# A change to a kernel

A Trainium2 kernel in raw Bass. Each change is traced through the code before it is run; then its result is given, and at the end why.

## The inputs

From the reference program:

~~~python
kernel_name = 'mk_adaln_d1_jaxref_r8_2d99ca'
_drawn_inputs = setup_inputs
def setup_inputs(seed: int=0):
    np.random.seed(seed)
    _w = jnp.asarray
    def _L0_attn_setup():
        import jax, jax.numpy as jnp
        import numpy as np
        B, S, D = (2, 256, 128)
        H = 16
        DK = 128
        DV = 128
        EPS = 1e-05
        key = jax.random.key(seed)
        k1, k2, k3, k4 = jax.random.split(key, 4)
        x = jax.random.normal(k1, (B, S, D), dtype=jnp.float32)
        Wq = jax.random.normal(k2, (DK, D), dtype=jnp.float32) * 0.02
        Wk = jax.random.normal(k3, (DK, D), dtype=jnp.float32) * 0.02
        Wv = jax.random.normal(k4, (DV, D), dtype=jnp.float32) * 0.02
        return {'x': x, 'Wq': Wq, 'Wk': Wk, 'Wv': Wv}
    _L0_attn_in = _L0_attn_setup()
    def _L0_ffn_setup():
        import jax, jax.numpy as jnp
        import numpy as np
        B, S, D, H, E, K = (2, 256, 128, 256, 8, 2)
        key = jax.random.key(seed)
        ks = jax.random.split(key, 8)
        s_in = 1.0 / np.sqrt(D)
        s_hid = 1.0 / np.sqrt(H)
        return {'x': jax.random.normal(ks[0], (B, S, D), dtype=jnp.float32), 'w1': jax.random.normal(ks[1], (E, D, H), dtype=jnp.float32) * s_in, 'b1': jax.random.normal(ks[2], (E, H), dtype=jnp.float32) * 0.01, 'w2': jax.random.normal(ks[3], (E, D, H), dtype=jnp.float32) * s_in, 'b2': jax.random.normal(ks[4], (E, H), dtype=jnp.float32) * 0.01, 'w3': jax.random.normal(ks[5], (E, H, D), dtype=jnp.float32) * s_hid, 'b3': jax.random.normal(ks[6], (E, D), dtype=jnp.float32) * 0.01, 'gate_w': jax.random.normal(ks[7], (D, E), dtype=jnp.float32) * s_in}
    _L0_ffn_in = _L0_ffn_setup()
    _L0_c = _w((lambda *s: np.random.randn(*s).astype(np.float32) * 0.05)(16, 128))
    _L0_wmod = _w((lambda *s: np.random.randn(*s).astype(np.float32) * 0.05)(128, 6 * 128) * 128 ** (-0.5))
    _d = {'L0_attn_x': _L0_attn_in['x'], 'L0_attn_Wq': _L0_attn_in['Wq'], 'L0_attn_Wk': _L0_attn_in['Wk'], 'L0_attn_Wv': _L0_attn_in['Wv'], 'L0_ffn_w1': _L0_ffn_in['w1'], 'L0_ffn_b1': _L0_ffn_in['b1'], 'L0_ffn_w2': _L0_ffn_in['w2'], 'L0_ffn_b2': _L0_ffn_in['b2'], 'L0_ffn_w3': _L0_ffn_in['w3'], 'L0_ffn_b3': _L0_ffn_in['b3'], 'L0_ffn_gate_w': _L0_ffn_in['gate_w'], 'L0_c': _L0_c, 'L0_wmod': _L0_wmod}
    _x0 = _d['L0_attn_x']
    _d['L0_attn_x'] = jax.random.normal(jax.random.fold_in(jax.random.key(seed), 1), (16, 512, 128), dtype=_x0.dtype)
    del _x0
    return _d
def setup_inputs(seed=0):
    import zlib
    import numpy as np
    out = dict(_drawn_inputs(seed))
    spreads = {}
    factors = {'L0_attn_Wq': 8.0,
     'L0_attn_Wk': 8.0,
     'L0_attn_Wv': 8.0,
     'L0_ffn_b1': 50.381,
     'L0_ffn_b2': 53.035,
     'L0_ffn_b3': 30.673}
    for name, (base, spread) in spreads.items():
        noise = np.random.default_rng([zlib.crc32(name.encode()), seed]).standard_normal(out[name].shape)
        drawn = base * np.exp(spread * noise) if base else spread * noise
        out[name] = jnp.asarray(drawn.astype(out[name].dtype))
    for name, factor in factors.items():
        out[name] = (out[name] * factor).astype(out[name].dtype)
    return out
~~~

## The kernel

This version passes the check below. Parts that the changes do not touch are left out, as marked.

~~~python
from contextlib import ExitStack
import numpy as np
import concourse.bass as bass
from concourse import mybir
F32 = mybir.dt.float32
BF16 = mybir.dt.bfloat16
F32R = mybir.dt.float32r
U32 = mybir.dt.uint32
I32 = mybir.dt.int32
ALU = mybir.AluOpType
ACT = mybir.ActivationFunctionType
AX_X = mybir.AxisListType.X
P = 128
NB, S, D = 16, 512, 128
HEADS, DK = 16, 8
G = D // DK
TOK = S // HEADS
PARTS = 3
Q_SLOTS = ((0, 3, 0), (3, 2, 1), (5, 1, 2))
K_SLOTS = (0, 3), (3, 2), (5, 1)
ROWS = 6 * DK
HALF = 64
N8 = HEADS // 2
# ... lines 24 to 26 left out
LOADS = 2 * len(Q_SLOTS)
MOVES = 2
PAIR = 2 * TOK
MCOLS = 32
BUFS = 3
TT = S // P
# ... lines 33 to 35 left out
GROUPS = ((0, 12), (12, 16))
BLK = 512
BT = BLK // P
BLOCKS = [((last - first) * S * 2 + E * (BLK - 1)) // BLK for first, last in GROUPS]
CAPS = [(last - first) * S + BLK for first, last in GROUPS]
# ... lines 41 to 44 left out
IDLE_TOKEN = 2 * NB * S
# ... lines 46 to 51 left out
DMA = 16
FRONT = ("x_turn", "q", "k", "v")
def misc_uses(b):
    uses = [
        (1, "max_rows", b - 1, 1), (5, "h_turn", b - 3, 0), (7, "logits", b - 3, 0), (12, "pos", b - 3, 0), (8, "mean", b - 2, 0),
        (9, "max_rows", b, 0), (10, "var", b - 2, 0), (15, "z_turn", b - 2, 0),
    ]
    uses += [(q, what, b + 2, 0) for q, what in ((3, "x_turn"), (4, "q"), (6, "k"), (11, "v"))]
# ... lines 60 to 66 stand in the diff
    return sorted(u for u in uses if 0 <= u[2] < NB)
def misc_table():
    order = [("x_turn", 0, 0), ("q", 0, 0), ("k", 0, 0), ("v", 0, 0)]
    for b in range(NB + 1):
        order += [u[1:] for u in misc_uses(b)]
    order += [
        ("pos", 13, 0), ("z_turn", 14, 0), ("h_turn", 14, 0), ("logits", 14, 0), ("mean", 15, 0), ("pos", 14, 0),
        ("var", 15, 0), ("z_turn", 15, 0), ("h_turn", 15, 0), ("logits", 15, 0), ("pos", 15, 0), ("count", 1, 0),
# ... lines 75 to 77 left out
def misc_index(what, b, g=0):
    return MISC[(what, b, g)]
# ... lines 80 to 83 left out
def build(nc, x, wqT, wkT, wvT, w1, b1T, w2, b2T, w3, b3, gate_w, cT, wmod, out):
    ctx = ExitStack()
    with ctx:
        def sb(name, shape, dt=F32):
            return ctx.enter_context(nc.sbuf_tensor(name, shape, dt))
        def sem(name):
# ... lines 90 to 97 stand in the diff
        inv_dram = dram("inv_dram", [2, G, S])
        x2_dram = dram("x2_dram", [NB, S, D])
        mod_dram = dram("mod_dram", [NB, 3 * D])
        b3_dram = dram("b3_dram", [E, PARTS, D], BF16)
        rows_dram = dram("rows_dram", [SPARE + IDLE * BLK, WIDE])
        y2_dram = dram("y2_dram", [IDLE_TOKEN + IDLE * BLK, D])
# ... lines 104 to 108 left out
        before = sb("before", [P, P])
        ones = sb("ones", [P, P])
        ones_bf = sb("ones_bf", [PARTS, P], BF16)
# ... lines 112 to 128 left out
        v_land = sb("v_land", [P, HEADS * 4, DK])
        Vt = sb("Vt", [P, 2, HEADS * 4, 2 * DK])
        probs = sb("probs", [P, 8, S])
        x_in = sb("x_in", [P, TT, D])
        x_stats = sb("x_stats", [P, TT, 6])
        x_mv = sb("x_mv", [P, TT, 2])
        x_ve = sb("x_ve", [P, TT])
        x_rstd = sb("x_rstd", [P, TT])
        x_shift = sb("x_shift", [P, TT])
        x_norm = sb("x_norm", [P, TT, D])
        hT = sb("hT", [P, S])
        q_f = sb("q_f", [P, S])
        k_f = sb("k_f", [P, S])
        v_f = sb("v_f", [P, TT, D])
        q_rest = sb("q_rest", [P, S])
        k_rest = sb("k_rest", [P, S])
        q_parts = sb("q_parts", [P, PARTS, S], BF16)
        k_parts = sb("k_parts", [P, PARTS, S], BF16)
        neg_max = sb("neg_max", [P, 2, 2, MCOLS // 2])
        max_rest = sb("max_rest", [P, 2, MCOLS // 2])
        max_parts = sb("max_parts", [P, 2, PARTS, MCOLS // 2], BF16)
        max_rows = sb("max_rows", [PARTS * MCOLS, P], BF16)
        o_sb = sb("o_sb", [P, 2, S])
# ... lines 152 to 154 left out
        h_back = sb("h_back", [P, S])
        x_back = sb("x_back", [P, TT, D])
        den_inv = sb("den_inv", [P, S])
        attn = sb("attn", [P, S])
        y = sb("y", [P, S])
# ... lines 160 to 169 left out
        z = sb("z", [P, S])
        x2_out = sb("x2_out", [P, TT, D])
        mod_all = sb("mod_all", [P, 2, 3, D])
        f_stats = sb("f_stats", [P, TT, 6])
        f_mv = sb("f_mv", [P, TT, 2])
        f_ve = sb("f_ve", [P, TT])
        f_rstd = sb("f_rstd", [P, TT])
        f_shift = sb("f_shift", [P, TT])
        f_norm = sb("f_norm", [P, TT, D])
        f_scaled = sb("f_scaled", [P, TT, D])
        rows = sb("rows", [P, 2, 2, TT, WIDE])
        h2T = sb("h2T", [P, S])
# ... lines 182 to 213 left out
        with ExitStack() as attention:
            for i in range(BUFS):
                Qt.append(attention.enter_context(nc.sbuf_tensor(f"Qt{i}", [P, N8, S], BF16)))
                Kt.append(attention.enter_context(nc.sbuf_tensor(f"Kt{i}", [P, N8, S], BF16)))
# ... lines 218 to 222 left out
        b3_parts = Kt[1][0:E].rearrange("p n q -> p (n q)")[:, 0:PARTS * D].rearrange("e (i c) -> e i c", i=PARTS)
# ... lines 224 to 227 left out
        b3_in = [sb(f"b3_in{i}", [PARTS, D], BF16) for i in range(RING)]
# ... lines 229 to 238 left out
        bank = [ctx.enter_context(nc.psum_tensor(f"bank{i}", [P, S], F32)) for i in range(8)]
# ... lines 240 to 266 left out
        s_misc_full = sem("s_misc_full")
# ... lines 268 to 272 left out
        s_x_rstd = sem("s_x_rstd")
        s_x_shift = sem("s_x_shift")
        s_x_norm = sem("s_x_norm")
        s_h_stored = sem("s_h_stored")
        s_split_q = [sem(f"s_split_q{i}") for i in range(4)]
        s_split_k = [sem(f"s_split_k{i}") for i in range(4)]
        s_q_stored = sem("s_q_stored")
        s_k_stored = sem("s_k_stored")
        s_v_stored = sem("s_v_stored")
        s_q_landed = sem("s_q_landed")
        s_k_landed = sem("s_k_landed")
        s_v_relaid = sem("s_v_relaid")
        s_v_loaded = sem("s_v_loaded")
        s_a = sem("s_a")
        s_max = sem("s_max")
        s_split_max = [sem(f"s_split_max{i}") for i in range(4)]
        s_max_moved = sem("s_max_moved")
# ... lines 290 to 308 left out
        s_y_shift = sem("s_y_shift")
# ... lines 310 to 317 left out
        s_f_rstd = sem("s_f_rstd")
        s_f_shift = sem("s_f_shift")
        s_f_norm = sem("s_f_norm")
        s_f_scaled = sem("s_f_scaled")
# ... lines 322 to 365 left out
        def has(b, first, last):
            return not isinstance(b, int) or first <= b <= last
# ... lines 368 to 379 left out
        def split(eng, src, rest, parts, done, k):
            eng.tensor_copy(parts[:, 0], src).then_inc(done[0], 1)
            eng.wait_ge(done[0], k + 1)
            eng.tensor_tensor(rest, src, parts[:, 0], ALU.subtract).then_inc(done[1], 1)
# ... lines 384 to 386 left out
            eng.tensor_tensor(parts[:, 2], rest, parts[:, 1], ALU.subtract).then_inc(done[3], 1)
# ... lines 388 to 392 left out
        def _(sp):
# ... lines 394 to 398 left out
            def x_load(b):
                if later(b):
                    wait_apart(sp, s_x_norm, TT * b)
                sp.dma_start(x_in[:], x[b].rearrange("(t p) c -> p t c", p=P)).then_inc(s_x_in, DMA)
            def front_store(b, what):
                if what == "x_turn":
                    wait_apart(sp, s_misc_read, misc_index("x_turn", b) + 1)
# ... lines 406 to 420 stand in the diff
                    sp.wait_ge(s_v_loaded, b * 4 * DMA)
                    sp.dma_start(v_dram.rearrange("(t p) c -> p t c", p=P), v_f[:]).then_inc(s_v_stored, DMA)
            def q_load(b):
                buf = b % BUFS
                if b >= BUFS:
                    sp.wait_ge(s_b, (b - BUFS + 1) * STEPS)
                elif b:
                    sp.wait_ge(s_w_rest, 2)
                sp.wait_ge(s_q_stored, (b + 1) * PARTS * DMA)
                for a in range(2):
# ... lines 431 to 437 stand in the diff
                buf = b % BUFS
                if b >= BUFS:
                    sp.wait_ge(s_b, (b - BUFS + 1) * STEPS)
                elif b == 0:
                    sp.wait_ge(s_clear, 3)
                else:
                    sp.wait_ge(s_clear_odd, 2 * b)
                    sp.wait_ge(s_b3_stored, DMA)
                sp.wait_ge(s_k_stored, (b + 1) * PARTS * DMA)
                for a in range(2):
# ... lines 448 to 454 stand in the diff
                    wait_apart(sp, s_v_relaid, b)
                sp.wait_ge(s_v_stored, (b + 1) * DMA)
                for g in range(4):
                    sp.dma_start(
                        v_land[32 * g:32 * g + TOK].rearrange("p (n i) d -> p n (i d)", n=HEADS),
                        v_dram.rearrange("(n p) (g w) -> g p n w", p=TOK, g=4)[g]).then_inc(s_v_loaded, DMA)
            def back_load(b, par):
# ... lines 462 to 467 left out
                for a in range(2):
                    for i in range(2):
                        row = 32 * (a + 2 * i)
                        sp.dma_start(den[HALF * a:HALF * a + HALF, TOK * i:TOK * i + TOK],
                                     o_dram[par, row + DK].rearrange("j (g s) -> j g s", s=TOK))\
                            .then_inc(s_den, DMA)
                for a in range(2):
                    for i in range(2):
                        row = 32 * (a + 2 * i)
                        sp.dma_start(num[:, 2 * a + i],
                                     o_dram[par, row:row + DK].rearrange("d j (g s) -> g d j s", s=TOK))\
# ... lines 479 to 482 left out
            def inv_load(b, par):
                sp.wait_ge(s_inv_stored, (b + 1) * DMA)
                sp.dma_start(den_inv[:], inv_dram[par].rearrange("(g o) s -> g o s", o=1).broadcast_to([G, DK, S]))\
                   .then_inc(s_back, DMA)
            def x_back_load(b):
                if later(b):
                    wait_apart(sp, s_misc_read, misc_index("z_turn", b - 1) + 1)
                sp.dma_start(x_back[:], x[b].rearrange("(t p) c -> p t c", p=P)).then_inc(s_x_back, DMA)
            def x2_store(b):
                wait_apart(sp, s_misc_read, misc_index("z_turn", b) + 1)
                sp.dma_start(x2_dram[b].rearrange("(t p) c -> p t c", p=P), x2_out[:]).then_inc(s_x2_stored, DMA)
            def mod_load(f):
# ... lines 495 to 498 left out
                sp.dma_start(mod_all[:, f % 2].rearrange("p j c -> p (j c)"), mod_dram[f:f + 1]
                             .broadcast_to([P, 3 * D])).then_inc(s_mod_all[f % 2], DMA)
# ... lines 501 to 511 left out
            def group_ready(g):
                for par in range(2):
                    count = sum(1 for f in range(GROUPS[g][1]) if f % 2 == par)
                    sp.wait_ge(s_scattered[par], 2 * TT * count * DMA)
# ... lines 516 to 529 left out
            def result_load(b):
# ... lines 531 to 535 left out
                sp.dma_start(gb_in[:, b % 2], mod_dram[b:b + 1, 2 * D:3 * D].broadcast_to([P, D]))\
# ... lines 537 to 540 left out
                sp.dma_start(y2_in[:, b % 2].rearrange("p t k c -> p t (k c)"),
                             y2_dram[2 * S * b:2 * S * (b + 1)].rearrange("(t p k) c -> p t (k c)", p=P, k=2))\
                    .then_inc(s_y2_in[b % 2], DMA)
# ... lines 544 to 582 stand in the diff
                    idle_fill(2 * b - 1)
            x_load(0)
            for dst, src in ((w_raw[0], w1), (w_raw[1], w2)):
# ... lines 586 to 592 left out
            front_store(0, "x_turn")
            x_load(1)
            front_store(0, "q")
            front_store(0, "k")
            q_load(0)
            k_load(0)
            front_store(0, "v")
            v_load(0)
# ... lines 601 to 633 left out
        def _(pool):
# ... lines 635 to 665 left out
            def split_q(b):
                wait_apart(pool, s_misc_read, misc_index("q", b) + 1)
                if later(b):
                    wait_apart(pool, s_q_stored, b * PARTS * DMA)
                split(pool, q_f[:], q_rest[:], q_parts, s_split_q, b)
            def split_k(b):
                wait_apart(pool, s_misc_read, misc_index("k", b) + 1)
                if later(b):
                    wait_apart(pool, s_k_stored, b * PARTS * DMA)
                split(pool, k_f[:], k_rest[:], k_parts, s_split_k, b)
            def split_max(b, side):
                n = 2 * b + side
                pool.wait_ge(s_max, (n + 1) * STEPS // 2)
                if n:
                    pool.wait_ge(s_misc_full, misc_index("max_rows", (n - 1) // 2, (n - 1) % 2) + 1)
                split(pool, neg_max[:, side], max_rest[:], max_parts[:].rearrange("p a i n -> p i a n"), s_split_max, n)
            def relay_v(b, par):
                wait_apart(pool, s_v_loaded, (b + 1) * 4 * DMA)
                if later(b, 2):
                    wait_apart(pool, s_pv, (b - 1) * QUADS)
                pool.tensor_copy(Vt[:, par, :, 0:DK], v_land[:]).then_inc(s_v_relaid, 1)
# ... lines 687 to 698 stand in the diff
            def y_normal(b):
                pool.wait_ge(s_y_rstd, b + 1)
                if b:
                    pool.wait_ge(s_z, b)
                pool.tensor_tensor(y_scale[:], mod[:, 2, b:b + 1], y_rstd[:], ALU.mult).then_inc(s_y_scale, 1)
                pool.wait_ge(s_y_scale, b + 1)
                if b:
                    pool.wait_ge(s_misc_full, misc_index("z_turn", b - 1) + 1)
                pool.tensor_scalar(z[:], y[:], y_mean[:], y_scale[:], ALU.subtract, ALU.mult).then_inc(s_z, 1)
            def add_h(b):
                pool.wait_ge(s_back, (b + 1) * 6 * DMA)
                for a in range(2):
                    half = slice(S // 2 * a, S // 2 * (a + 1))
                    pool.tensor_tensor(attn[:, half].rearrange("p (j i s) -> p j i s", j=4, i=2),
                                       num[:, 2 * a:2 * a + 2].rearrange("p i (j s) -> p j i s", s=TOK),
                                       den_inv[:, half].rearrange("p (j i s) -> p j i s", j=4, i=2), ALU.mult)\
# ... lines 715 to 718 left out
                pool.tensor_tensor(y[:], attn[:], h_back[:], ALU.add).then_inc(s_y, 1)
            def front_power(f):
                pool.wait_ge(s_f_ve, f + 1)
# ... lines 722 to 734 stand in the diff
                                   ALU.mult).then_inc(s_f_scaled, 1)
                pool.wait_ge(s_f_scaled, f + 1)
                if f >= 2:
# ... lines 738 to 740 left out
                for k in range(2):
                    pool.tensor_tensor(rows[:, par, k, :, 0:D], f_scaled[:],
                                       mod_all[:, par, 0].unsqueeze(1).broadcast_to([P, TT, D]), ALU.add)\
                        .then_inc(s_h_row, 1)
                tokens(f)
            def tokens(f):
                if f >= NB - 2:
                    pool.wait_ge(s_scattered[f % 2], 2 * TT * (f // 2) * DMA)
                for k in range(2):
                    pool.iota(rows[:, f % 2, k, :, AT_TOKEN].bitcast(I32), [[2 * P, TT]], base=2 * S * f + k,
# ... lines 751 to 757 left out
            def front_hits(f):
# ... lines 759 to 761 left out
                if f:
                    pool.wait_ge(s_misc_full, misc_index("pos", f - 1) + 1)
# ... lines 764 to 789 left out
                                            rows[:, f % 2, k, t], None).then_inc(s_scattered[f % 2], DMA)
            def stage(b, par):
                if has(b, 1, NB):
# ... lines 793 to 798 stand in the diff
                    front_rows(b - 3)
                if b in (1, 2):
                    idle_rows(2 * b - 2)
                if b == 0:
# ... lines 803 to 809 stand in the diff
                    add_h(b - 2)
                if has(b, 1, NB - 3):
# ... lines 812 to 814 left out
                if has(b, 0, NB - 1):
# ... lines 816 to 818 left out
                    split_k(2)
                if has(b, 3, NB):
# ... lines 821 to 829 stand in the diff
                    scatter(b - 3, 0)
            x_power(0)
            pool.wait_ge(s_x_rstd, 1)
# ... lines 833 to 849 left out
            def piece(n):
                steps = {
                    0: lambda: (front_slots(NB - 3), scatter(NB - 3, 0)), 1: lambda: (front_power(NB - 2), scatter(NB - 3, 1)),
                    2: lambda: add_h(NB - 1), 3: lambda: tokens(NB - 2), 5: lambda: front_hits(NB - 2),
                    7: lambda: (front_slots(NB - 2), scatter(NB - 2, 0)), 8: lambda: scatter(NB - 2, 1),
                    9: lambda: y_power(NB - 1), 11: lambda: front_power(NB - 1), 12: lambda: tokens(NB - 1),
# ... lines 856 to 864 left out
        def _(dve):
# ... lines 866 to 870 left out
            def modulation():
# ... lines 872 to 876 left out
                link(dve.tensor_scalar(mod_sign[:], gates, 0.0, 2.0, ALU.is_ge, ALU.mult))
                link(dve.tensor_scalar(mod_sign[:], mod_sign[:], 1.0, None, ALU.subtract))
                link(dve.tensor_tensor(mod_abs[:], mod_sign[:], gates, ALU.mult))
                link(dve.tensor_scalar(mod_abs[:], mod_abs[:], 0.25, None, ALU.max))
                dve.tensor_tensor(gates, mod_sign[:], mod_abs[:], ALU.mult).then_inc(s_mod, 1)
# ... lines 882 to 889 left out
            def front_stats(b, tiles):
                if tiles[0] == 0:
                    dve.wait_ge(s_x_in, (b + 1) * DMA)
                    if b >= 2:
                        dve.wait_ge(s_x_norm, TT * b)
                for t in tiles:
                    dve.bn_stats(x_stats[:, t], x_in[:, t]).then_inc(s_x_stats, 1)
            def front_shift(b):
                dve.wait_ge(s_x_rstd, b + 1)
                if b:
                    dve.wait_ge(s_x_norm, TT * b)
                dve.scalar_tensor_tensor(x_shift[:], x_mv[:, :, 0], -1.0, x_rstd[:], ALU.mult, ALU.mult)\
                    .then_inc(s_x_shift, 1)
# ... lines 903 to 924 left out
            def end_dev(b):
                dve.wait_ge(s_misc_full, misc_index("mean", b) + 1)
# ... lines 927 to 929 left out
                dve.wait_ge(s_misc_read, misc_index("mean", b) + 1)
                dve.tensor_tensor(y_dev[:], y_mv[:, 0:1], y_mean[:], ALU.subtract).then_inc(s_y_dev, 1)
                dve.wait_ge(s_y_dev, b + 1)
                dve.tensor_tensor(y_dev2[:], y_dev[:], y_dev[:], ALU.mult).then_inc(s_y_dev2, 1)
                dve.wait_ge(s_y_dev2, b + 1)
                dve.tensor_tensor(y_sq[:], y_dev2[:], y_mv[:, 1:2], ALU.add).then_inc(s_y_sq, 1)
            def end_var(b):
                dve.wait_ge(s_misc_full, misc_index("var", b) + 1)
                dve.tensor_scalar(y_ve[:], misc[:, 0:1], EPS, None, ALU.add).then_inc(s_misc_read, 1)
            def end_shift(b):
                dve.wait_ge(s_y_rstd, b + 1)
                if later(b):
                    dve.wait_ge(s_z, b)
                dve.tensor_tensor(y_scale[:], mod[:, 2, bass.ds(b, 1)], y_rstd[:], ALU.mult).then_inc(s_y_scale, 1)
                dve.wait_ge(s_y_scale, b + 1)
                dve.scalar_tensor_tensor(y_shift[:], y_mean[:], -1.0, y_scale[:], ALU.mult, ALU.mult)\
                    .then_inc(s_y_shift, 1)
            def end_x2(b):
                dve.wait_ge(s_misc_full, misc_index("z_turn", b) + 1)
                if later(b):
                    dve.wait_ge(s_x2_stored, b * DMA)
                    dve.wait_ge(s_f_norm, TT * b)
# ... lines 952 to 954 left out
            def front_x2(f):
                dve.wait_ge(s_misc_read, misc_index("z_turn", f) + 1)
                for t in range(TT):
                    dve.bn_stats(f_stats[:, t], x2_out[:, t]).then_inc(s_f_stats, 1)
                if f:
                    dve.wait_ge(s_f_norm, TT * f)
                aggregate(f_stats, f_mv, f_ve, f, s_f_stats, s_f_mv, s_f_ve)
            def front_rows(f):
                par = f % 2
                dve.wait_ge(s_f_norm, TT * (f + 1))
                dve.wait_ge(s_mod_all[par], (f // 2 + 1) * DMA)
                dve.tensor_tensor(f_scaled[:], f_norm[:], mod_all[:, par, 1].unsqueeze(1).broadcast_to([P, TT, D]),
                                  ALU.mult).then_inc(s_f_scaled, 1)
                dve.wait_ge(s_f_scaled, f + 1)
                dve.wait_ge(s_scattered[par], 2 * TT * (f // 2) * DMA)
                dve.tensor_tensor(rows[:, par, 0, :, 0:D], f_scaled[:],
                                  mod_all[:, par, 0].unsqueeze(1).broadcast_to([P, TT, D]), ALU.add).then_inc(s_h_row, 1)
            def front_shift2(f):
                dve.wait_ge(s_f_rstd, f + 1)
                dve.scalar_tensor_tensor(f_shift[:], f_mv[:, :, 0], -1.0, f_rstd[:], ALU.mult, ALU.mult).then_inc(s_f_shift, 1)
            def front_top(f):
                dve.wait_ge(s_misc_full, misc_index("logits", f) + 1)
                dve.tensor_copy(logits[:].rearrange("p t e -> p (t e)"), misc[:, 0:TT * E]).then_inc(s_misc_read, 1)
                dve.wait_ge(s_misc_read, misc_index("logits", f) + 1)
# ... lines 979 to 983 left out
                dve.tensor_tensor(top_gap[:], top[:, :, 0], top[:, :, 1], ALU.subtract).then_inc(s_gap, 1)
            def front_pick(f):
                dve.wait_ge(s_top, TT * (f + 1))
                dve.tensor_tensor(tied[:], logits[:].unsqueeze(1).broadcast_to([P, 2, TT, E]),
                                  top[:, :, 0:2].rearrange("p t k -> p k t").unsqueeze(3).broadcast_to([P, 2, TT, E]),
                                  ALU.is_equal).then_inc(s_tied, 1)
                codes = code8[:].unsqueeze(1).broadcast_to([P, TT, E])
                dve.wait_ge(s_tied, f + 1)
                dve.tensor_tensor(coded[:], tied[:], code8[:].unsqueeze(1).unsqueeze(1).broadcast_to([P, 2, TT, E]),
                                  ALU.mult).then_inc(s_coded, 1)
                if f:
                    dve.wait_ge(s_hits, f)
                for k in range(2):
# ... lines 997 to 999 left out
                    dve.tensor_tensor(pick[:, k], best[:, k].unsqueeze(2).broadcast_to([P, TT, E]), codes,
                                      ALU.is_equal).then_inc(s_pick, 1)
                    if k == 0:
                        dve.wait_ge(s_pick, 2 * f + 1)
                        dve.scalar_tensor_tensor(coded[:, 1], pick[:, 0], -2.0 * E, coded[:, 1], ALU.mult, ALU.add)                            .then_inc(s_coded, 1)
            def front_score(f):
# ... lines 1006 to 1012 left out
                dve.tensor_tensor(score[:, 1], gap_exp[:], score[:, 0], ALU.mult).then_inc(s_score, 1)
            def front_place(f):
                dve.wait_ge(s_misc_full, misc_index("pos", f) + 1)
                dve.tensor_tensor(placed[:], pick[:], misc[:, 0:TT * E].rearrange("p (t e) -> p t e", e=E)
                                  .unsqueeze(1).broadcast_to([P, 2, TT, E]), ALU.mult).then_inc(s_misc_read, 1)
                dve.wait_ge(s_misc_read, misc_index("pos", f) + 1)
# ... lines 1019 to 1021 left out
            def table(g):
# ... lines 1023 to 1028 left out
                dve.wait_ge(s_misc_full, misc_index("count", g) + 1)
# ... lines 1030 to 1032 left out
                dve.tensor_tensor(n_f[:], misc[0:1, 0:E], region[0:1, g], ALU.subtract).then_inc(s_misc_read, 1)
                dve.wait_ge(s_misc_read, misc_index("count", g) + 1)
# ... lines 1035 to 1037 left out
                put(dve.tensor_tensor(upto_all[:], first_e[:], blocks_f[:].unsqueeze(1).broadcast_to([1, E, E]), ALU.mult))
                put(dve.tensor_reduce(upto[:], upto_all[:], AX_X, ALU.add))
                put(dve.scalar_tensor_tensor(jump[:], blocks_f[:], -float(BLK), jump_base[:, g], ALU.mult, ALU.add))
                put(dve.tensor_tensor(passed[:, 0:nb], block_no[:, 0:nb].unsqueeze(2).broadcast_to([1, nb, E]),
                                      upto[:].unsqueeze(1).broadcast_to([1, nb, E]), ALU.is_ge))
# ... lines 1043 to 1045 left out
                put(dve.tensor_tensor(jumped[:, 0:nb], passed[:, 0:nb], jump[:].unsqueeze(1).broadcast_to([1, nb, E]),
                                      ALU.mult))
                put(dve.tensor_reduce(block_at_f[:, 0:nb], jumped[:, 0:nb], AX_X, ALU.add))
                put(dve.scalar_tensor_tensor(block_at_f[:, 0:nb], block_no[:, 0:nb], float(BLK), block_at_f[:, 0:nb],
                                             ALU.mult, ALU.add))
                put(dve.tensor_scalar(block_at[g][:, 0:nb], block_at_f[:, 0:nb], float(BASES[g]), None, ALU.add))
                assert step[0] == TABLE * (g + 1)
            def stage(b, par):
                for r in range(QUADS):
                    if b == NB and r == 4:
                        table(0)
                    top, pick, score = (12, 12, 15) if b == NB else (8, 9, 11)
                    stats, dev, var = (10, 13, 15) if b == NB else (7, 9, 11)
# ... lines 1059 to 1064 stand in the diff
                            front_pick(b - 3)
                        if r == score:
                            front_score(b - 3)
                        if r == 13 and b < NB:
                            front_place(b - 3)
# ... lines 1070 to 1080 stand in the diff
                        if r == stats:
                            end_stats(b - 2)
                        if r == dev:
# ... lines 1084 to 1089 stand in the diff
                        end_x2(b - 2)
            def first_front():
                modulation()
                front_stats(0, range(TT))
                aggregate(x_stats, x_mv, x_ve, 0, s_x_stats, s_x_mv, s_x_ve)
                front_shift(0)
# ... lines 1096 to 1098 left out
            dve.wait_ge(s_misc_read, misc_index("q", 0) + 1)
            split(dve, q_f[:], q_rest[:], q_parts, s_split_q, 0)
            dve.wait_ge(s_misc_read, misc_index("k", 0) + 1)
            split(dve, k_f[:], k_rest[:], k_parts, s_split_k, 0)
            front_stats(1, range(TT))
            aggregate(x_stats, x_mv, x_ve, 1, s_x_stats, s_x_mv, s_x_ve)
            for k in range(2):
                dve.wait_ge(s_w_first, k + 1)
                at = slice(HID * k, HID * (k + 1))
                dve.tensor_tensor(w12_parts[:, :, 1, at], w_raw[k], w12_parts[:, :, 0, at].bitcast(F32), ALU.subtract)\
                    .then_inc(s_w_rest, 1)
            front_shift(1)
            over_stages(dve, stage)
            def piece(n):
                steps = {
                    0: lambda: (front_place(NB - 3), end_inv(NB - 1)), 1: lambda: (end_x2(NB - 2), front_x2(NB - 2)),
                    2: lambda: front_shift2(NB - 2), 3: lambda: (front_rows(NB - 2), end_stats(NB - 1)),
                    5: lambda: (front_top(NB - 2), front_pick(NB - 2)), 6: lambda: (front_score(NB - 2), end_dev(NB - 1)),
                    7: lambda: front_place(NB - 2), 8: lambda: end_var(NB - 1), 10: lambda: end_shift(NB - 1),
                    11: lambda: (end_x2(NB - 1), front_x2(NB - 1)), 12: lambda: front_shift2(NB - 1),
# ... lines 1119 to 1126 left out
            def rest(n):
# ... lines 1128 to 1130 left out
                dve.tensor_tensor(ht_rest[n % 2][:], ht_bank[:], ht_first[n % 2][:].bitcast(F32), ALU.subtract)\
                    .then_inc(s_ht_rest, 1)
            def gate(n, c):
# ... lines 1134 to 1137 left out
                dve.scalar_tensor_tensor(hidden[n % 2][:, c], up_value[c][:], w3b_cur[n % 3][:, HC * D + HC + c:HC * D + HC + c + 1],
                                         gate_act[c], ALU.add, ALU.mult).then_inc(s_hid, 1)
            def weigh(n):
# ... lines 1141 to 1143 left out
                dve.tensor_tensor(y_rows[n % Y_RING][:], y_bank[:].rearrange("p (t c) -> p t c", t=BT),
                                  row_in[n % RING][:, :, AT_W:AT_W + 1].broadcast_to([P, BT, D]), ALU.mult)\
                    .then_inc(s_y_row, 1)
            def finish(b):
# ... lines 1148 to 1154 left out
                dve.tensor_tensor(y_gated, y_sum, gb_in[:, b % 2].unsqueeze(1).broadcast_to([P, TT, D]), ALU.mult)\
# ... lines 1156 to 1175 left out
        def _(act):
# ... lines 1177 to 1179 left out
            def evacuate(what, b, g=0):
                act.wait_ge(s_misc_full, misc_index(what, b, g) + 1)
                if what == "x_turn":
                    if later(b):
                        act.wait_ge(s_h_stored, b * DMA)
                    ins = act.activation(hT[:], misc[:], ACT.Identity, bias=mod[:, 0, bass.ds(b, 1)],
                                         scale=mod[:, 1, bass.ds(b, 1)])
# ... lines 1187 to 1198 left out
                if what == "max_rows":
                    if g or later(b):
                        act.wait_ge(s_max_moved, (2 * b + g) * MOVES * DMA)
                    ins = act.activation(max_rows[:], misc_bf[0:PARTS * MCOLS, 0:P], ACT.Copy)
                if what == "h_turn":
                    if later(b):
                        act.wait_ge(s_misc_full, misc_index("logits", b - 1) + 1)
                    ins = act.activation(h2T[:], misc[:], ACT.Copy)
                ins.then_inc(s_misc_read, 1)
            def front_norm(b, tiles):
                if tiles[0] == 0:
                    act.wait_ge(s_x_shift, b + 1)
                    if later(b):
                        act.wait_ge(s_misc_full, misc_index("x_turn", b - 1) + 1)
                for t in tiles:
# ... lines 1214 to 1220 stand in the diff
            def max_move(b, side):
                act.wait_ge(s_misc_read, misc_index("max_rows", b, side) + 1)
                for a in range(2):
                    row, at = HALF * a + ROWS, PARTS * MCOLS // 2 * a
                    act.dma_start(Qt[b % BUFS][row:row + PARTS, 4 * side:4 * side + 4]
                                  .rearrange("i n (c p) -> i (n c) p", p=P),
                                  max_rows[at:at + PARTS * MCOLS // 2]).then_inc(s_max_moved, DMA)
# ... lines 1228 to 1243 left out
                act.dma_start(o_dram[b % 2, :, g], o_sb[:, g % 2]).then_inc(s_o_stored[g % 2], DMA)
            def front_gap(f):
                act.wait_ge(s_gap, f + 1)
# ... lines 1247 to 1257 stand in the diff
                    for q, what, ub, g in misc_uses(b):
                        if q == r - 1 and what == "max_rows":
                            max_move(ub, g)
                    done = r - 1 + QUADS - LAG
                    if 1 <= r <= LAG + 1 and done % 4 == 0 and has(b, 1, NB):
                        o_store(b - 1, done // 4 - 1)
                for r in range(QUADS):
                    before(r)
                    if r < LAG and has(b, 1, NB):
                        exps(b - 1, r + QUADS - LAG, lambda: halfway(r))
                    elif r >= LAG and has(b, 0, NB - 1):
# ... lines 1269 to 1271 left out
                    if r <= LAG and (r + QUADS - LAG) % 4 == 0 and has(b, 1, NB):
                        copy_o(b - 1, (r + QUADS - LAG) // 4 - 1)
            front_norm(0, range(TT))
            for what in ("x_turn", "q", "k", "v"):
# ... lines 1276 to 1279 left out
            front_norm(1, range(TT))
            over_stages(act, stage)
            def piece(n):
                steps = {
                    3: lambda: front_norm2(NB - 2), 4: lambda: row_copy(NB - 2),
                    5: lambda: evacuate("h_turn", NB - 2), 6: lambda: front_gap(NB - 2), 11: lambda: end_z(NB - 1),
                    13: lambda: front_norm2(NB - 1), 14: lambda: row_copy(NB - 1),
                    15: lambda: evacuate("h_turn", NB - 1), 16: lambda: front_gap(NB - 1),
# ... lines 1288 to 1298 stand in the diff
            def first(n):
                act.wait_ge(s_ht, n + 1)
                if n >= 2:
# ... lines 1302 to 1317 left out
            def silu(n, c):
# ... lines 1319 to 1323 left out
                act.activation(gate_act[c], up_gate[c][:], ACT.Silu, bias=w3b_cur[n % 3][:, HC * D + c:HC * D + c + 1])\
# ... lines 1325 to 1343 left out
        def _(pe):
# ... lines 1345 to 1355 left out
            def fill(what, b, g=0):
                n = misc_index(what, b, g)
                if n:
                    pe.wait_ge(s_misc_read, n)
                if what == "x_turn":
                    pe.wait_ge(s_x_norm, TT * (b + 1))
                    for t in range(TT):
                        ins = pe.transpose(misc[:, P * t:P * t + P], x_norm[:, t], ident[:])
# ... lines 1364 to 1370 left out
                if what == "max_rows":
                    pe.wait_ge(s_split_max[3], 2 * b + g + 1)
                    ins = pe.transpose(misc_bf[0:PARTS * MCOLS, 0:P], max_parts[:].rearrange("p a i n -> p (a i n)"),
# ... lines 1374 to 1397 left out
                if what == "count":
                    pe.wait_ge(s_ahead, (TT + 1) * GROUPS[b][1])
                    ins = pe.matmul(misc[:, 0:E], ones[:], in_all[:, b], start=True, stop=True)
                ins.then_inc(s_misc_full, 1)
            def pass_a(b, r, h):
                g, c = r // 4, r % 4
                a, n = head(g, h)
                first = HALF * a
                m = b * STEPS + 4 * r + h
                if r + h == 0:
                    pe.wait_ge(s_q_landed, (b + 1) * LOADS * DMA)
                    pe.wait_ge(s_k_landed, (b + 1) * LOADS * DMA)
                if m >= 3:
                    pe.wait_ge(s_max, m - 2)
                pe.matmul(score_a[m % 3][:], Qt[b % BUFS][first:first + ROWS, n, P * c:P * c + P],
                          Kt[b % BUFS][first:first + ROWS, n], start=True, stop=True).then_inc(s_a, 1)
            def pass_b(b, j, k):
# ... lines 1415 to 1422 left out
                pe.matmul(score_b[m % 3][:], Kt[b % BUFS][first:first + ROWS + PARTS, n, P * c:P * c + P],
                          Qt[b % BUFS][first:first + ROWS + PARTS, n], start=True, stop=True).then_inc(s_b, 1)
            def values(b, par, j):
# ... lines 1426 to 1431 left out
                for h in range(4):
                    a, n = head(g, h)
                    ins = pe.matmul(pv_bank[32 * h:32 * h + 2 * DK, :], Vt[:, par, 4 * (N8 * a + n) + c],
# ... lines 1435 to 1437 left out
            def stage(b, par):
                for r in range(QUADS):
                    for h in range(4):
                        if has(b, 0, NB - 1):
                            pass_a(b, r, h)
                        if r < LAG and has(b, 1, NB):
                            pass_b(b - 1, r + QUADS - LAG, h)
                        if r >= LAG and has(b, 0, NB - 1):
# ... lines 1446 to 1450 left out
                    if r <= LAG and has(b, 1, NB):
                        values(b - 1, 1 - par, r + QUADS - LAG - 1)
                    if r > LAG and has(b, 0, NB - 1):
                        values(b, par, r - LAG - 1)
            for what in ("x_turn", "q", "k", "v"):
                fill(what, 0)
            over_stages(pe, stage)
            def piece(n):
                steps = {
# ... lines 1460 to 1463 left out
                    18: lambda: fill("count", 1),
# ... lines 1465 to 1531 left out
~~~

## The check

Each version is built for the chip and then run in the instruction-level simulator with its race detector on. The run must end, and the outputs must be finite and agree with the reference within bounds. A version can fail by a data race, a semaphore race, a deadlock, NaN or inf, wrong values, a read of memory that it has not written, or a refusal by the build. The simulator fills memory that was never written with NaN and refuses most reads of bytes that still belong to an earlier tile.

## Change 1, to the kernel above

~~~diff
--- before.py
+++ after.py
@@ -60,7 +60,7 @@
     if b == 0:
         uses = [u for u in uses if u[2] == 0]
         uses += [(q, what, 1, 0) for q, what in enumerate(FRONT)]
-        uses += [(q, what, 2, 0) for q, what in zip((6, 7, 8, 11), FRONT)]
+        uses += [(q, what, 2, 0) for q, what in zip((7, 8, 10, 11), FRONT)]
     if b == NB:
         uses = [(1, "max_rows", b - 1, 1), (3, "count", 0, 0), (9, "h_turn", b - 3, 0), (11, "logits", b - 3, 0),
                 (12, "mean", b - 2, 0), (14, "var", b - 2, 0)]
@@ -90,8 +90,8 @@
             return ctx.enter_context(nc.semaphore(name))
         def dram(name, shape, dt=F32):
             return nc.dram_tensor(name, shape, dt, kind="Internal").ap()
-        q_dram = dram("q_dram", [PARTS, DK, HEADS, G, TOK], BF16)
-        k_dram = dram("k_dram", [PARTS, DK, HEADS, G, TOK], BF16)
+        q_dram = dram("q_dram", [2, PARTS, DK, HEADS, G, TOK], BF16)
+        k_dram = dram("k_dram", [2, PARTS, DK, HEADS, G, TOK], BF16)
         v_dram = dram("v_dram", [S, D])
         h_dram = dram("h_dram", [NB, D, S])
         o_dram = dram("o_dram", [2, P, 4, S])
@@ -279,8 +279,8 @@
         s_q_stored = sem("s_q_stored")
         s_k_stored = sem("s_k_stored")
         s_v_stored = sem("s_v_stored")
-        s_q_landed = sem("s_q_landed")
-        s_k_landed = sem("s_k_landed")
+        s_q_landed = [sem(f"s_q_landed{i}") for i in range(2)]
+        s_k_landed = [sem(f"s_k_landed{i}") for i in range(2)]
         s_v_relaid = sem("s_v_relaid")
         s_v_loaded = sem("s_v_loaded")
         s_a = sem("s_a")
@@ -406,15 +406,17 @@
                     sp.dma_start(h_dram[b], hT[:]).then_inc(s_h_stored, DMA)
                 if what == "q":
                     sp.wait_ge(s_split_q[3], b + 1)
-                    sp.wait_ge(s_q_landed, b * LOADS * DMA)
+                    if b >= 2:
+                        sp.wait_ge(s_q_landed[b % 2], b // 2 * LOADS * DMA)
                     for i in range(PARTS):
-                        sp.dma_start(q_dram[i].rearrange("d n g s -> g d n s"),
+                        sp.dma_start(q_dram[b % 2, i].rearrange("d n g s -> g d n s"),
                                      q_parts[:, i].rearrange("c (n s) -> c n s", s=TOK)).then_inc(s_q_stored, DMA)
                 if what == "k":
                     sp.wait_ge(s_split_k[3], b + 1)
-                    sp.wait_ge(s_k_landed, b * LOADS * DMA)
+                    if b >= 2:
+                        sp.wait_ge(s_k_landed[b % 2], b // 2 * LOADS * DMA)
                     for i in range(PARTS):
-                        sp.dma_start(k_dram[i].rearrange("d n g s -> g d n s"),
+                        sp.dma_start(k_dram[b % 2, i].rearrange("d n g s -> g d n s"),
                                      k_parts[:, i].rearrange("c (n s) -> c n s", s=TOK)).then_inc(s_k_stored, DMA)
                 if what == "v":
                     sp.wait_ge(s_misc_read, misc_index("v", b) + 1)
@@ -431,9 +433,9 @@
                     for slot, count, part in Q_SLOTS:
                         row = HALF * a + DK * slot
                         sp.dma_start(Qt[buf][row:row + DK * count].rearrange("r n q -> r (n q)"),
-                                     q_dram[part:part + 1, :, N8 * a:N8 * a + N8]
+                                     q_dram[b % 2, part:part + 1, :, N8 * a:N8 * a + N8]
                                      .rearrange("i d n g s -> i d (n g s)")
-                                     .broadcast_to([count, DK, N8 * S])).then_inc(s_q_landed, DMA)
+                                     .broadcast_to([count, DK, N8 * S])).then_inc(s_q_landed[b % 2], DMA)
             def k_load(b):
                 buf = b % BUFS
                 if b >= BUFS:
@@ -448,8 +450,8 @@
                     for slot, count in K_SLOTS:
                         row = HALF * a + DK * slot
                         sp.dma_start(Kt[buf][row:row + DK * count].rearrange("r n q -> r (n q)"),
-                                     k_dram[0:count, :, N8 * a:N8 * a + N8]
-                                     .rearrange("j d n g s -> (j d) (n g s)")).then_inc(s_k_landed, DMA)
+                                     k_dram[b % 2, 0:count, :, N8 * a:N8 * a + N8]
+                                     .rearrange("j d n g s -> (j d) (n g s)")).then_inc(s_k_landed[b % 2], DMA)
             def v_load(b):
                 if later(b):
                     wait_apart(sp, s_v_relaid, b)
@@ -544,39 +546,39 @@
             def f_store(b):
                 sp.wait_ge(s_fin, b + 1)
                 sp.dma_start(out[b].rearrange("(t p) c -> p t c", p=P), y_out[:, b % 2]).then_inc(s_out[b % 2], DMA)
-            def front(b):
-                for what in FRONT:
-                    front_store(b, what)
-            def loads(b):
-                q_load(b)
-                v_load(b)
-                k_load(b)
             def stage(b, par):
                 if b == 0:
                     x_load(2)
-                    front(1)
-                    loads(1)
+                    for what in FRONT:
+                        front_store(1, what)
+                    q_load(1)
+                    k_load(1)
+                    v_load(1)
                 if has(b, 2, NB + 1):
                     x_back_load(b - 2)
                 if has(b, 3, NB + 2):
                     x2_store(b - 3)
                     mod_load(b - 3)
-                if has(b, 1, NB - 2):
-                    q_load(b + 1)
-                    v_load(b + 1)
-                if has(b, 0, NB - 4):
-                    x_load(b + 3)
                 if has(b, 2, NB + 1):
                     inv_store(b - 2, par)
                     inv_load(b - 2, par)
                 if has(b, 1, NB - 2):
+                    q_load(b + 1)
                     k_load(b + 1)
+                if has(b, 0, NB - 4):
+                    x_load(b + 3)
                 if b == NB:
                     idle_store(0)
                 if b in (1, 2):
                     idle_fill(2 * b - 2)
                 if has(b, 0, NB - 3):
-                    front(b + 2)
+                    front_store(b + 2, "x_turn")
+                    front_store(b + 2, "q")
+                    front_store(b + 2, "k")
+                if has(b, 1, NB - 2):
+                    v_load(b + 1)
+                if has(b, 0, NB - 3):
+                    front_store(b + 2, "v")
                 if has(b, 1, NB):
                     back_load(b - 1, 1 - par)
                 if b in (1, 2):
@@ -687,12 +689,6 @@
             def x_power(b):
                 pool.wait_ge(s_x_ve, b + 1)
                 pool.tensor_tensor(x_rstd[:], x_ve[:], neg_half[:], ALU.pow).then_inc(s_x_rstd, 1)
-            def x_normal(b):
-                pool.wait_ge(s_x_rstd, b + 1)
-                pool.wait_ge(s_misc_full, misc_index("x_turn", b - 1) + 1)
-                for t in range(TT):
-                    pool.tensor_scalar(x_norm[:, t], x_in[:, t], x_mv[:, t, 0:1], x_rstd[:, t:t + 1],
-                                       ALU.subtract, ALU.mult).then_inc(s_x_norm, 1)
             def y_power(b):
                 pool.wait_ge(s_misc_read, misc_index("var", b) + 1)
                 pool.tensor_tensor(y_rstd[:], y_ve[:], neg_half[:, 0:1], ALU.pow).then_inc(s_y_rstd, 1)
@@ -722,13 +718,6 @@
                 pool.tensor_tensor(f_rstd[:], f_ve[:], neg_half[:], ALU.pow).then_inc(s_f_rstd, 1)
             def front_rows(f):
                 par = f % 2
-                front_power(f)
-                pool.wait_ge(s_f_rstd, f + 1)
-                pool.tensor_tensor(f_shift[:], f_mv[:, :, 0], f_rstd[:], ALU.mult).then_inc(s_f_shift, 1)
-                pool.wait_ge(s_f_shift, f + 1)
-                for t in range(TT):
-                    pool.tensor_scalar(f_norm[:, t], x2_out[:, t], f_rstd[:, t:t + 1], f_shift[:, t:t + 1],
-                                       ALU.mult, ALU.subtract).then_inc(s_f_norm, 1)
                 pool.wait_ge(s_f_norm, TT * (f + 1))
                 pool.wait_ge(s_mod_all[par], (f // 2 + 1) * DMA)
                 pool.tensor_tensor(f_scaled[:], f_norm[:], mod_all[:, par, 1].unsqueeze(1).broadcast_to([P, TT, D]),
@@ -793,6 +782,8 @@
                     split_max(b - 1, 1)
                 if has(b, 0, NB - 1):
                     relay_v(b, par)
+                if has(b, 3, NB):
+                    front_power(b - 3)
                 if has(b, 4, NB):
                     scatter(b - 4, 1)
                 if has(b, 3, NB):
@@ -803,7 +794,6 @@
                     split_q(1)
                     split_k(1)
                     x_power(2)
-                    x_normal(2)
                 if has(b, 1, NB - 3):
                     split_q(b + 2)
                 if has(b, 2, NB + 1):
@@ -821,9 +811,9 @@
                     front_hits(b - 3)
                 if has(b, 0, NB - 4):
                     x_power(b + 3)
-                    x_normal(b + 3)
                 if has(b, 2, NB + 1):
                     y_power(b - 2)
+                if b == NB:
                     y_normal(b - 2)
                 if has(b, 3, NB - 1):
                     front_slots(b - 3)
@@ -1059,6 +1049,8 @@
                     if has(b, 3, NB):
                         if r == 0:
                             front_x2(b - 3)
+                        if r == 2:
+                            front_shift2(b - 3)
                         if r == top:
                             front_top(b - 3)
                         if r == pick:
@@ -1070,11 +1062,15 @@
                     if b == 0 and r == 2:
                         front_stats(2, range(TT))
                         aggregate(x_stats, x_mv, x_ve, 2, s_x_stats, s_x_mv, s_x_ve)
+                    if b == 0 and r == 5:
+                        front_shift(2)
                     if has(b, 0, NB - 4):
                         if r in (8, 9):
                             front_stats(b + 3, range(2 * (r - 8), 2 * (r - 8) + 2))
                         if r == 10:
                             aggregate(x_stats, x_mv, x_ve, b + 3, s_x_stats, s_x_mv, s_x_ve)
+                        if r == 13:
+                            front_shift(b + 3)
                     if has(b, 2, NB + 1):
                         if r == 2:
                             end_inv(b - 2)
@@ -1084,6 +1080,8 @@
                             end_dev(b - 2)
                         if r == var:
                             end_var(b - 2)
+                        if r == 13 and b < NB:
+                            end_shift(b - 2)
                     if has(b, 0, NB - 1):
                         maxima(b, r)
                     if r == 15 and has(b, 2, NB - 1):
@@ -1214,7 +1212,7 @@
                     act.activation(x_norm[:, t], x_in[:, t], ACT.Identity, bias=x_shift[:, t:t + 1],
                                    scale=x_rstd[:, t:t + 1]).then_inc(s_x_norm, 1)
             def end_z(b):
-                act.wait_ge(s_y_shift, 1)
+                act.wait_ge(s_y_shift, b + 1 if b < NB - 1 else NB - 1)
                 if later(b):
                     act.wait_ge(s_misc_full, misc_index("z_turn", b - 1) + 1)
                 act.activation(z[:], y[:], ACT.Identity, bias=y_shift[:], scale=y_scale[:]).then_inc(s_z, 1)
@@ -1247,11 +1245,26 @@
                 if f:
                     act.wait_ge(s_score, 3 * f)
                 act.activation(gap_exp[:], top_gap[:], ACT.Exp, scale=-1.0).then_inc(s_gap_exp, 1)
+            def front_norm2(f):
+                act.wait_ge(s_f_shift, f + 1)
+                if f:
+                    act.wait_ge(s_f_scaled, f)
+                for t in range(TT):
+                    act.activation(f_norm[:, t], x2_out[:, t], ACT.Identity, bias=f_shift[:, t:t + 1],
+                                   scale=f_rstd[:, t:t + 1]).then_inc(s_f_norm, 1)
             def stage(b, par):
                 def before(r):
                     for q, what, ub, g in misc_uses(b):
                         if q == r - 1 and what in ("x_turn", "q", "k", "v", "max_rows", "h_turn"):
                             evacuate(what, ub, g)
+                    if r == 3 and has(b, 3, NB):
+                        front_norm2(b - 3)
+                    if r == 6 and b == 0:
+                        front_norm(2, range(TT))
+                    if r in (14, 15) and has(b, 0, NB - 4):
+                        front_norm(b + 3, range(2 * (r - 14), 2 * (r - 14) + 2))
+                    if r == 14 and has(b, 2, NB - 1):
+                        end_z(b - 2)
                     if r == (13 if b == NB else 10) and has(b, 3, NB):
                         front_gap(b - 3)
                 def halfway(r):
@@ -1288,11 +1301,6 @@
                 }
                 if n in steps:
                     steps[n]()
-            def front_norm2(f):
-                act.wait_ge(s_f_shift, f + 1)
-                for t in range(TT):
-                    act.activation(f_norm[:, t], x2_out[:, t], ACT.Identity, bias=f_shift[:, t:t + 1],
-                                   scale=f_rstd[:, t:t + 1]).then_inc(s_f_norm, 1)
             def row_copy(f):
                 act.wait_ge(s_h_row, 2 * f + 1)
                 act.activation(rows[:, f % 2, 1, :, 0:D], rows[:, f % 2, 0, :, 0:D], ACT.Copy).then_inc(s_h_row, 1)
@@ -1405,8 +1413,8 @@
                 first = HALF * a
                 m = b * STEPS + 4 * r + h
                 if r + h == 0:
-                    pe.wait_ge(s_q_landed, (b + 1) * LOADS * DMA)
-                    pe.wait_ge(s_k_landed, (b + 1) * LOADS * DMA)
+                    pe.wait_ge(s_q_landed[b % 2], (b // 2 + 1) * LOADS * DMA)
+                    pe.wait_ge(s_k_landed[b % 2], (b // 2 + 1) * LOADS * DMA)
                 if m >= 3:
                     pe.wait_ge(s_max, m - 2)
                 pe.matmul(score_a[m % 3][:], Qt[b % BUFS][first:first + ROWS, n, P * c:P * c + P],
~~~

### Trace

1. Hunks in order.
- `misc_uses(0)`: batch 2's front uses go from rounds 6, 7, 8, 11 to 7, 8, 10, 11.
- `q_dram`, `k_dram` gain a leading dimension of 2; `s_q_landed`, `s_k_landed` become two semaphores each.
- `front_store`, `q_load`, `k_load` index by `b % 2`.
- The SP `stage` is reordered: `x_load(b+3)` after `k_load(b+1)`, `v_load(b+1)` after the q and k stores.
- Pool loses `x_normal` and the norm inside `front_rows`; `front_power(b-3)` moves up; `y_normal` remains only at `b == NB`.
- DVE gains `front_shift2` (round 2), `front_shift` (5 and 13), `end_shift` (13).
- ACT gains `front_norm2` (3), `front_norm` (6, 14, 15), `end_z` (14), with new waits in `end_z` and `front_norm2`.
- PE's landed waits take parity.

2. DRAM shapes. `q_dram[b % 2, i]` is [8,16,16,32], which fits `"d n g s -> g d n s"`. `q_dram[b % 2, part:part+1, :, ...]` keeps five dimensions i d n g s; the k slice likewise. Every access carries the parity, so a batch reads what it stored.

3. Landed counts. Can the store for b overwrite data still being loaded? Store 2 waits `s_q_landed[0]` for 1*LOADS*16, which is load 0 whole. Store 3 waits parity 1 for the same, load 1. Store 15 waits parity 1 for 7 sets: batches 1, 3, ..., 13. Parity-mates cannot mix, since load b+2 waits for store b+2, which waited for load b in full. PE's wait of b//2+1 sets is therefore exact: batch 15 needs 8. The Trainium skill's DMA page warns that two DMAs in flight on one semaphore make an intermediate count meaningless; only full sets are waited for here.

4. Stored counts. `s_q_stored` is still single. Load b+1 waits (b+2)*48 and store b+2 comes later on SP, so no later store fills that count. In stage 0, `q_load(1)` and `k_load(1)` precede store 2.

5. v order. Store "v" of b+2 waits `s_v_loaded` for (b+2)*4*16, needing `v_load(b+1)` issued. For b>=1 it stands directly before; for b=0 `v_load(1)` was issued at the top. `v_load(b+1)` needs `relay_v(b)`, which precedes `split_q(b+2)` on Pool, and that relay needs `v_load(b)` from stage b-1. Nothing loops.

6. Stage 0 misc order: x_turn/q/k/v of 1 at 0..3, x_turn 2 at 7, q 2 at 8, max_rows 0 at 9, k 2 at 10, v 2 at 11. Could k behind max_rows block? `split_max(0, 0)` needs half of the maxima, done after DVE round 7. Pool would hang only if `split_k(2)` came before that split. `split_max(b, 0)`'s call is in a left-out line; the printed `split_k(2)` ends the block under `has(b, 0, NB - 1)`. No printed line shows the bad order.

7. Batch 2's norm. `x_load(2)` needs `s_x_norm` 8, from before the stages. DVE round 2 makes stats. Pool's `x_power(2)` follows `split_k(1)`, whose k is evacuated at ACT round 3. DVE round 5 shifts, ACT round 6 norms, PE round 7 transposes. Each waits only on earlier rounds. `front_norm(2)` also waits for x_turn 1, filled at 0.

8. Steady x path, b=5. Norm 7 was done in stage 4 at rounds 14 and 15, so `x_load(8)` passes 4*8=32. Stats at 8 and 9, aggregate 10, Pool `x_power(8)` after `front_hits(2)`, DVE shift at 13, ACT norm at 14. x_turn 7 was filled at 3, so `x_norm` is free. `x_rstd` is rewritten only after `s_x_ve`, behind DVE's wait for all norms through 7; `x_shift` waits the same. Last, b=12 handles batch 15. The sign is right: shift = -mean*rstd, then rstd*x + shift.

9. f path, b=5, f=2. DVE round 0 `front_x2(2)`, Pool `front_power(2)`, DVE round 2 `front_shift2`, ACT round 3 `front_norm2`, Pool `front_rows`. Pool reaches `front_power` after `split_max(4,1)` and `relay_v(5)`, both fed by stage 4. DVE puts `front_shift2` before `end_inv`. h_turn at 5 then waits for rows that depend on round 3 only. `f_norm` reuse is held by `s_f_scaled` >= f; `f_shift` and `f_rstd` reuse by `front_x2`'s `s_f_norm` >= 4f. The tail's norm of 14 needs `s_f_scaled` 14, supplied by Pool's f=13 in stage 16.

10. y path. DVE var at 11, Pool `y_power`, DVE `end_shift` at 13, ACT `end_z` at 14, PE z_turn at 15, DVE `end_x2` at 15 after maxima. In round 13 DVE first does `front_place`, needing pos at 12, which needs Pool's `front_hits`; Pool's `x_power` and `y_power` follow those hits and need nothing from round 13. No cycle.

11. Counts. `end_shift` runs for 0..13, giving `s_y_shift` 14; `end_z(13)` waits 14. Pool does 14 in stage 16 without a shift. `end_shift(15)` gives 15, and `end_z(15)` waits NB-1=15. `s_y_scale` reaches 14, Pool makes 15, DVE 16, and each wait is b+1. Pool waits `s_z` 14 before its increment and DVE waits 15 before the last, so the mixed incrementers are ordered.

12. `y` is now read by ACT instead of Pool. Can Pool's next `add_h` overwrite it early? The middle of `add_h` is left out. A printed chain suffices: `end_z(b)` -> `s_z` -> z_turn -> `end_x2` -> `front_x2` -> `s_f_ve` -> `front_power(b)`, which precedes `add_h(b+1)` on Pool in stage b+3. At b=13 it is stage 16; batch 14's z is Pool's own, and piece 1's `front_power(14)` precedes `add_h(15)`. ACT's read sees y through DVE's stats chain. `y_scale` and `y_shift` are guarded by `s_z` >= b.

13. New operands. ACT Identity with [P,1] scale and bias from SBUF is a form the Trainium skill's ScalarE page gives. DVE's `scalar_tensor_tensor` has all operands in SBUF from partition 0. Removed Pool waits belonged to removed ops; x2_out reuse still waits `s_f_norm` and `s_x2_stored`.

14. Forecast: no fault followed from a printed line. The riskiest access is ACT's read of `y`, closed by `front_power` ahead of `add_h`; the remaining doubt is hidden Pool lines in stage 0. A pass is expected.

Verdict before the run: it passes the check (chance of passing: 83 in 100).

### Result

The version passed the check. It also gave the right result on a Trainium2 chip.

## Why change 1 passed

A near version failed with a semaphore race:

~~~text
SemaphoreRace: PE (I-14679) waits for semaphore $142 s_q_landed >= 192, which can be met by SP (I-122) (incremented it to 112), SP (I-123) (incremented it to 128), SP (I-124) (incremented it to 144), SP (I-125) (incremented it to 160), SP (I-126) (incremented it to 176), SP (I-127) (incremented it to 192) and also by SP (I-162) (incremented it to 208), SP (I-163) (incremented it to 224), SP (I-164) (incremented it to 240), SP (I-165) (incremented it to 256), SP (I-166) (incremented it to 272), SP (I-167) (incremented it to 288): on hardware the wait may pass after either.
~~~

From that version to this one:

~~~diff
--- before.py
+++ after.py
@@ -280,6 +280,6 @@
         s_k_stored = sem("s_k_stored")
         s_v_stored = sem("s_v_stored")
-        s_q_landed = sem("s_q_landed")
-        s_k_landed = sem("s_k_landed")
+        s_q_landed = [sem(f"s_q_landed{i}") for i in range(2)]
+        s_k_landed = [sem(f"s_k_landed{i}") for i in range(2)]
         s_v_relaid = sem("s_v_relaid")
         s_v_loaded = sem("s_v_loaded")
@@ -408,5 +408,5 @@
                     sp.wait_ge(s_split_q[3], b + 1)
                     if b >= 2:
-                        sp.wait_ge(s_q_landed, (b - 1) * LOADS * DMA)
+                        sp.wait_ge(s_q_landed[b % 2], b // 2 * LOADS * DMA)
                     for i in range(PARTS):
                         sp.dma_start(q_dram[b % 2, i].rearrange("d n g s -> g d n s"),
@@ -415,5 +415,5 @@
                     sp.wait_ge(s_split_k[3], b + 1)
                     if b >= 2:
-                        sp.wait_ge(s_k_landed, (b - 1) * LOADS * DMA)
+                        sp.wait_ge(s_k_landed[b % 2], b // 2 * LOADS * DMA)
                     for i in range(PARTS):
                         sp.dma_start(k_dram[b % 2, i].rearrange("d n g s -> g d n s"),
@@ -436,5 +436,5 @@
                                      q_dram[b % 2, part:part + 1, :, N8 * a:N8 * a + N8]
                                      .rearrange("i d n g s -> i d (n g s)")
-                                     .broadcast_to([count, DK, N8 * S])).then_inc(s_q_landed, DMA)
+                                     .broadcast_to([count, DK, N8 * S])).then_inc(s_q_landed[b % 2], DMA)
             def k_load(b):
                 buf = b % BUFS
@@ -452,5 +452,5 @@
                         sp.dma_start(Kt[buf][row:row + DK * count].rearrange("r n q -> r (n q)"),
                                      k_dram[b % 2, 0:count, :, N8 * a:N8 * a + N8]
-                                     .rearrange("j d n g s -> (j d) (n g s)")).then_inc(s_k_landed, DMA)
+                                     .rearrange("j d n g s -> (j d) (n g s)")).then_inc(s_k_landed[b % 2], DMA)
             def v_load(b):
                 if later(b):
@@ -1414,6 +1414,6 @@
                 m = b * STEPS + 4 * r + h
                 if r + h == 0:
-                    pe.wait_ge(s_q_landed, (b + 1) * LOADS * DMA)
-                    pe.wait_ge(s_k_landed, (b + 1) * LOADS * DMA)
+                    pe.wait_ge(s_q_landed[b % 2], (b // 2 + 1) * LOADS * DMA)
+                    pe.wait_ge(s_k_landed[b % 2], (b // 2 + 1) * LOADS * DMA)
                 if m >= 3:
                     pe.wait_ge(s_max, m - 2)
~~~

The place most likely to break is the count that PE takes before a batch's first score matmul.

In the version before change 1, the q store of batch b waited `sp.wait_ge(s_q_landed, b * LOADS * DMA)`. With LOADS = 6 and DMA = 16, batch 2 needed 192, which is loads 0 and 1 complete. `q_load(2)` waits for that store through `s_q_stored`, so load 2 could not add to the count PE awaited for batch 1.

Two DRAM copies let the near version relax that wait to `(b - 1) * LOADS * DMA`, which is 96 for batch 2. Load 2 could then be in flight beside load 1 on one semaphore. The message shows it: `s_q_landed >= 192` can be met by I-122 to I-127 (112 to 192) and also by I-162 to I-167 (208 to 288).

The passing version increments `s_q_landed[b % 2]`, and PE waits for `(b // 2 + 1) * LOADS * DMA`. Batch 1 needs 96 on index 1. Load 3, the next on that index, follows a store waiting for `b // 2 * LOADS * DMA` = 96 there, so only load 1 can meet PE's wait. The k lines have the same form; no run shows their race (not run).

The message gives the deciding rule. The skill's DMA page agrees: one semaphore per in-flight slot, not one per stream.

The trace in hindsight. Step 3 decided it: it shows that load b+2 waits for store b+2, which waits for load b in full, so "Parity-mates cannot mix". The near version had no such separation between neighbours: loads 1 and 2 counted on one semaphore, and a full count no longer stood between them.

One sentence of step 6 is not supported: `split_k(2)` cannot stand under `has(b, 0, NB - 1)` alone, since every stage would then split batch 2 again, so its own condition must be among the left-out lines.

Step 14 named ACT's read of `y` as the riskiest access. Step 12 closes it, although some links of its "printed chain", the z_turn fill on PE among them, are left out of the listing. The near version's run points to the landed counts instead.

Step 6 rests on left-out Pool lines around `split_k(2)`. Step 9's claim about what h_turn waits for also rests on a fill that is left out. The pass shows that neither place holds a fault in this version: the run ended with no deadlock and no race reported. The correct result on the chip is a separate observation.

To carry over. When a buffer is doubled and a store's wait on loads is relaxed, check whether two batches' loads can now be in flight on one semaphore. If so, and a wait's count can be met by either batch's loads, keep the store's wait for the full count or give each in-flight slot its own semaphore, with its next load ordered after the previous full count or after the wait for it.
